# A change to a kernel

A Trainium2 kernel in Tile for eight cores. Each change is traced through the code before it is run; then its result is given, and at the end why.

## The inputs

From the reference program:

~~~python
kernel_name = 'mk_adj_resnorm_d4_adj_64_5ce835'
~~~

The reference program's inputs, by name, type and shape, before any split over the cores:

~~~text
x: bfloat16 [3327, 64]
adj: bfloat16 [3327, 3327]
L0_gnn_t: bfloat16 [1]
L1_gnn_att_W: bfloat16 [128, 1]
L1_gnn_att_b: bfloat16 [1]
L2_gnn_W: bfloat16 [2, 128, 64]
L3_gnn_weight: bfloat16 [64, 64]
L3_gnn_bias: bfloat16 [64]
~~~

## The kernel

This version passes the check below.

~~~python
from contextlib import ExitStack
import numpy as np
import concourse.bass as bass
import concourse.tile as tile
from concourse import mybir
F32 = mybir.dt.float32
BF = mybir.dt.bfloat16
ALU = mybir.AluOpType
ACT = mybir.ActivationFunctionType
AX = mybir.AxisListType.X
N = 3327
D = 64
NT = 26
MAIN = 24
XB = 3071
T = NT + 4
NI = 416
NC = 73
EPS = 2.0 ** -18
ZMAX = float(np.float32(1.0 - 1e-07))
K2 = float(np.log((1.0 + float(np.float32(ZMAX))) / (1.0 - float(np.float32(ZMAX)))))
GROUPS = [list(range(8))]
CHUNKS = [(0, 0), (1, 128), (2, 256), (3, 288)]
def input_shard_spec():
    return {}
def _consts():
    j = np.arange(128)
    tri = -128.0 * (j[:, None] > j[None, :]).astype(np.float32) + 12800.0 * np.eye(128, dtype=np.float32)
    cen = np.zeros((128, 64), dtype=np.float32)
    cen[:64] = np.eye(64, dtype=np.float32) - 1.0 / 64.0
    base = np.concatenate([np.eye(128, dtype=np.float32), tri, cen], axis=1)
    hot = np.zeros((8, 64, 4, 32), dtype=np.float32)
    for r in range(8):
        hot[r, :, r % 4, :] = 1.0
    return base, hot.reshape(512, 128)
def kernel(tc, ins, outs):
    nc = tc.nc
    x, adj = ins["x"], ins["adj"]
    out = outs[0]
    v, s, g, pe = nc.vector, nc.scalar, nc.gpsimd, nc.tensor
    base_np, hot_np = _consts()
    base_d = nc.inline_tensor(base_np, name="base_d")
    hot_d = nc.inline_tensor(hot_np, name="hot_d")
    with ExitStack() as st:
        const = st.enter_context(tc.tile_pool(name="const", bufs=1))
        big = st.enter_context(tc.tile_pool(name="big", bufs=1))
        small = st.enter_context(tc.tile_pool(name="small", bufs=1))
        ps = st.enter_context(tc.tile_pool(name="ps", bufs=1, space=bass.MemoryType.PSUM))
        def wide(name, dt=F32):
            return ps.tile([128, 2, 512], dt, name=name, tag="cp", bufs=2)
        pid = nc.sync.partition_id()
        X = big.tile([128, T, D], BF, name="X")
        xj = x[0:3072, :].rearrange("(t p) d -> p t d", p=128)
        nc.sync.dma_start(out=X[:, 0:3, :], in_=x[bass.ds(pid * 384, 384), :].rearrange("(c p) d -> p c d", p=128))
        nc.sync.dma_start(out=X[0:96, 3, :], in_=x[bass.ds(pid * 384 + 288, 96), :])
        nc.sync.dma_start(out=X[96:128, 3, :], in_=x[bass.ds(pid * 32 + XB, 32), :])
        nc.scalar.dma_start(out=X[:, 4:12, :], in_=xj[:, 0:8, :])
        nc.scalar.dma_start(out=X[:, 12:28, :], in_=xj[:, 8:24, :])
        nc.scalar.dma_start(out=X[:, 28:30, :], in_=x[XB:N, :].rearrange("(t p) d -> p t d", p=128))
        wbc = const.tile([128, 2, D], BF, name="wbc")
        nc.scalar.dma_start(out=wbc[:].rearrange("p a d -> p (a d)"),
                            in_=ins["L1_gnn_att_W"][:, :].rearrange("k o -> o k").to_broadcast([128, 128]))
        bbc = const.tile([128, 1], BF, name="bbc")
        nc.scalar.dma_start(out=bbc[:], in_=ins["L1_gnn_att_b"][:].unsqueeze(0).to_broadcast([128, 1]))
        AT = big.tile([128, NT, NI], BF, name="AT")
        for c0, c1 in ((0, 12), (12, 24)):
            nc.sync.dma_start(out=AT[:, c0:c1, 0:384], in_=adj[bass.ds(pid * 384, 384), c0 * 128:c1 * 128], transpose=True)
            nc.sync.dma_start(out=AT[:, c0:c1, 384:416], in_=adj[bass.ds(pid * 32 + XB, 32), c0 * 128:c1 * 128], transpose=True)
        nc.sync.dma_start(out=AT[:, 24:26, 0:384], in_=adj[bass.ds(pid * 384, 384), XB:N], transpose=True)
        nc.sync.dma_start(out=AT[:, 24:26, 384:416], in_=adj[bass.ds(pid * 32 + XB, 32), XB:N], transpose=True)
        v.memset(AT[0:1, 24, :], 0.0)
        base = const.tile([128, 320], BF, name="base")
        g.dma_start(base[:], base_d[:, :])
        ident, tri, cen = base[:, 0:128], base[:, 128:256], base[0:64, 256:320]
        pidg = nc.gpsimd.partition_id()
        hot = const.tile([64, 128], BF, name="hot")
        g.dma_start(hot[:], hot_d[bass.ds(pidg * 64, 64), :])
        W2 = const.tile([64, 2, 2, D], BF, name="W2")
        nc.sync.dma_start(out=W2[:], in_=ins["L2_gnn_W"][:, :, :].rearrange("h (a k) e -> k h a e", a=2))
        W3 = const.tile([64, D], BF, name="W3")
        nc.sync.dma_start(out=W3[:], in_=ins["L3_gnn_weight"][:, :])
        b3 = const.tile([128, D], BF, name="b3")
        nc.sync.dma_start(out=b3[:], in_=ins["L3_gnn_bias"][:].unsqueeze(0).to_broadcast([128, D]))
        def cvec(val, nm):
            t = const.tile([128, 1], F32, name=nm)
            v.memset(t[:], val)
            return t
        c_eps0 = cvec(1e-5 / 0.81, "c_eps0")
        c_m1 = cvec(-1.0, "c_m1")
        c_h = cvec(-0.5, "c_h")
        c_ph = cvec(0.5, "c_ph")
        neg128 = const.tile([128, 128], BF, name="neg128")
        g.memset(neg128[:], -128.0)
        def bc(ap, shape):
            return ap.unsqueeze(2).to_broadcast(shape)
        def sm(nm, n=T):
            return small.tile([128, n], F32, name=nm)
        def power(dst, src, expo):
            g.tensor_tensor(dst, src, expo[:].to_broadcast([128, src.shape[1]]), op=ALU.pow)
        st.enter_context(tc.manual_schedule(engines={mybir.EngineType.Activation}))
        BN = small.tile([128, T, 6], F32, name="BN")
        SRC = big.tile([128, T, NC], BF, name="SRC")
        SZ = small.tile([128, T, 4], BF, name="SZ")
        IL = small.tile([128, 4, D], BF, name="IL")
        dots = big.tile([128, T, D], BF, name="dots")
        x1o = small.tile([128, 4, D], F32, name="x1o")
        mean, md, var, rstd = sm("mean"), sm("md"), sm("var"), sm("rstd")
        p2, beta, bsg, bab, rb, rab = sm("p2"), sm("beta"), sm("bsg"), sm("bab"), sm("rb"), sm("rab")
        lr, un, pni, zz, z1, art = sm("lr"), sm("un"), sm("pni"), sm("zz"), sm("z1"), sm("art")
        d1, d2 = sm("d1"), sm("d2")
        P12, e1, e2 = sm("P12", 8), sm("e1", 8), sm("e2", 8)
        pp = small.tile([128, 4, D], F32, name="pp")
        g.memset(SRC[:, 4:T, 64:65], 1.0)
        g.memset(SRC[:, 4:T, 68:70], 1.0)
        g.memset(SZ[:, 0:4, 2:4], 1.0)
        g.memset(SZ[:, 4:T, 0:2], 1.0)
        def norm(a, b):
            r = slice(a, b)
            for k in range(a, b):
                v.bn_stats(BN[:, k, :], X[:, k, :])
            v.tensor_tensor(mean[:, r], BN[:, r, 1], BN[:, r, 4], op=ALU.add)
            v.tensor_tensor(md[:, r], BN[:, r, 1], BN[:, r, 4], op=ALU.subtract)
            v.tensor_tensor(var[:, r], BN[:, r, 2], BN[:, r, 5], op=ALU.add)
            v.scalar_tensor_tensor(md[:, r], md[:, r], 16.0, md[:, r], op0=ALU.mult, op1=ALU.mult)
            v.tensor_tensor(var[:, r], var[:, r], md[:, r], op=ALU.add)
            s.activation(rstd[:, r], var[:, r], ACT.Sqrt, bias=c_eps0[:], scale=1.0 / D)
            v.tensor_scalar(mean[:, r], mean[:, r], 0.5, None, op0=ALU.mult)
            v.reciprocal(rstd[:, r], rstd[:, r])
            for k in range(a, b):
                v.tensor_scalar(SRC[:, k, 0:D], X[:, k, :], mean[:, k:k + 1], rstd[:, k:k + 1], op0=ALU.subtract, op1=ALU.mult)
            for k0 in range(a, b, 12):
                k1 = min(k0 + 12, b)
                tmp = big.tile([128, 12, D], F32, name=f"tmp{k0}", tag="tt", bufs=7)[:, 0:k1 - k0, :]
                s.activation(tmp, SRC[:, k0:k1, 0:D], ACT.Square)
                v.tensor_reduce(p2[:, k0:k1], tmp, axis=AX, op=ALU.add)
            v.tensor_scalar(beta[:, r], p2[:, r], -1.0, 1.0, op0=ALU.mult, op1=ALU.add)
            v.tensor_scalar(bsg[:, r], beta[:, r], 0.0, 2.0, op0=ALU.is_ge, op1=ALU.mult)
            v.scalar_tensor_tensor(bab[:, r], bsg[:, r], -1.0, beta[:, r], op0=ALU.add, op1=ALU.mult)
            v.tensor_scalar(bab[:, r], bab[:, r], 1e-6, None, op0=ALU.max)
            v.reciprocal(rab[:, r], bab[:, r])
            v.scalar_tensor_tensor(rb[:, r], bsg[:, r], -1.0, rab[:, r], op0=ALU.add, op1=ALU.mult)
        def split3(val, t1, t2, h, m, l):
            v.tensor_copy(h, val)
            v.tensor_tensor(t1, val, h, op=ALU.subtract)
            v.tensor_copy(m, t1)
            v.tensor_tensor(l, t1, m, op=ALU.subtract)
        def jcols(a, b):
            r = slice(a, b)
            split3(p2[:, r], d1[:, r], d2[:, r], SRC[:, r, 65], SRC[:, r, 66], SRC[:, r, 67])
            g.tensor_copy(SRC[:, r, 70:72], SRC[:, r, 65:67])
            g.tensor_copy(SRC[:, r, 72], SRC[:, r, 65])
        def icols():
            r = slice(0, 4)
            v.scalar_tensor_tensor(pp[:], SRC[:, r, 0:D], -4.0, bc(rb[:, r], [128, 4, D]), op0=ALU.mult, op1=ALU.mult)
            v.tensor_copy(IH[:, :, 0:D], pp[:])
            v.tensor_tensor(IL[:], pp[:], IH[:, :, 0:D], op=ALU.subtract)
            P1, P2 = P12[:, 0:4], P12[:, 4:8]
            v.tensor_scalar(P1, p2[:, r], 2.0, 2.0 * EPS, op0=ALU.mult, op1=ALU.add)
            v.tensor_tensor(P1, P1, rb[:, r], op=ALU.mult)
            v.tensor_scalar(P1, P1, 1.0, None, op0=ALU.add)
            v.tensor_scalar(P2, p2[:, r], 2.0 * EPS, 2.0, op0=ALU.mult, op1=ALU.add)
            v.tensor_tensor(P2, P2, rb[:, r], op=ALU.mult)
            v.tensor_scalar(P2, P2, -1.0, None, op0=ALU.add)
            split3(P1, e1[:, 0:4], e2[:, 0:4], IH[:, :, 64], IH[:, :, 68], IH[:, :, 69])
            split3(P2, e1[:, 4:8], e2[:, 4:8], IH[:, :, 65], IH[:, :, 70], IH[:, :, 72])
            v.tensor_copy(IH[:, :, 66:68], IH[:, :, 65:66].to_broadcast([128, 4, 2]))
            v.tensor_copy(IH[:, :, 71:72], IH[:, :, 70:71])
        def flip(dst, src, w, n, copy, tiles):
            pt = ps.tile([128, 1024], BF, name="pt", tag="cp", bufs=2)
            for o, k in enumerate(tiles):
                pe.transpose(pt[0:w, 128 * o:128 * (o + 1)], src(k), ident)
            for a, b, d in n:
                copy(d, pt[0:w, a:b])
        IH = small.tile([128, 4, NC], BF, name="IH")
        RH = small.tile([NC, NI], BF, name="RH")
        RL = small.tile([64, NI], BF, name="RL")
        RZ = small.tile([4, NI], BF, name="RZ")
        LT = big.tile([NC, NT, 128], BF, name="LT")
        LZ = big.tile([4, NT, 128], BF, name="LZ")
        def own_flip(dst, src, w, copy):
            flip(dst, lambda c: src[:, c, 0:w], w, [(0, 384, dst[:, 0:384]), (480, 512, dst[:, 384:416])], copy, range(4))
        def tile_flip(dst, src, w, t0, t1, copy):
            flip(dst, lambda t: src[:, t + 4, 0:w], w,
                 [(0, 128 * (t1 - t0), dst[:, t0:t1, :].rearrange("k t p -> k (t p)"))], copy, range(t0, t1))
        norm(0, 12)
        for c in range(4):
            v.tensor_scalar(x1o[:, c, :], X[:, c, :], mean[:, c:c + 1], rstd[:, c:c + 1], op0=ALU.subtract, op1=ALU.mult)
        icols()
        jcols(4, 12)
        own_flip(RH, IH, NC, s.copy)
        own_flip(RL, IL, D, s.copy)
        tile_flip(LT, SRC, NC, 0, 8, s.copy)
        norm(12, T)
        jcols(12, T)
        for t0, t1 in ((8, 16), (16, 24), (24, 26)):
            tile_flip(LT, SRC, NC, t0, t1, v.tensor_copy)
        v.tensor_scalar(un[:], p2[:], 1e-30, None, op0=ALU.max)
        power(un[:], un[:], c_ph)
        g.tensor_tensor(dots[:, 4:T, :], SRC[:, 4:T, 0:D], wbc[:, 1:2, :].to_broadcast([128, NT, D]), op=ALU.mult)
        g.tensor_tensor(dots[:, 0:4, :], SRC[:, 0:4, 0:D], wbc[:, 0:1, :].to_broadcast([128, 4, D]), op=ALU.mult)
        v.tensor_reduce(lr[:], dots[:], axis=AX, op=ALU.add)
        v.reciprocal(pni[:], un[:])
        v.tensor_scalar(zz[:], un[:], ZMAX, None, op0=ALU.min)
        v.tensor_scalar(z1[:], zz[:], 1.0, None, op0=ALU.add)
        v.tensor_scalar(zz[:], zz[:], -1.0, 1.0, op0=ALU.mult, op1=ALU.add)
        v.reciprocal(zz[:], zz[:])
        v.tensor_tensor(zz[:], zz[:], z1[:], op=ALU.mult)
        def logits():
            s.activation(art[:], zz[:], ACT.Ln)
            v.scalar_tensor_tensor(art[:], art[:], 0.5, pni[:], op0=ALU.mult, op1=ALU.mult)
            v.tensor_tensor(lr[:], lr[:], art[:], op=ALU.mult)
            v.tensor_scalar(lr[:, 0:4], lr[:, 0:4], bbc[:], None, op0=ALU.add)
            v.tensor_copy(SZ[:, 0:4, 0], lr[:, 0:4])
            v.tensor_tensor(SZ[:, 0:4, 1], lr[:, 0:4], SZ[:, 0:4, 0], op=ALU.subtract)
            v.tensor_copy(SZ[:, 4:T, 2], lr[:, 4:T])
            v.tensor_tensor(SZ[:, 4:T, 3], lr[:, 4:T], SZ[:, 4:T, 2], op=ALU.subtract)
            own_flip(RZ, SZ, 4, v.tensor_copy)
            for t0, t1 in ((0, 8), (8, 16), (16, 24), (24, 26)):
                tile_flip(LZ, SZ, 4, t0, t1, v.tensor_copy)
        S = ps.tile([128, 4, 67], F32, name="S", tag="S", bufs=1)
        NP = NT // 2
        SQ, TT, RR, LL, SIG = {}, {}, {}, {}, {}
        gA, gB = list(range(0, 7)), list(range(7, NP))
        def cmat(k):
            cp = wide("cp")
            for h in range(2):
                t = 2 * k + h
                pe.matmul(cp[:, h, 0:NI], lhsT=LT[:, t, :], rhs=RH[:, :], start=True, stop=False)
                pe.matmul(cp[:, h, 0:NI], lhsT=LT[0:64, t, :], rhs=RL[:, :], start=False, stop=True)
            return cp
        def cpart(k):
            cp = cmat(k)
            sq = big.tile([128, 2, NI], F32, name=f"sq{k}", tag="sq", bufs=8)
            for h in range(2):
                s.activation(sq[:, h, :], cp[:, h, 0:NI], ACT.Square, scale=rb[:, 2 * k + h + 4:2 * k + h + 5])
            tt = big.tile([128, 2, NI], F32, name=f"tt{k}", tag="tt", bufs=7)
            s.activation(tt[:], sq[:], ACT.Ln, bias=c_m1[:])
            SQ[k], TT[k] = sq, tt
        def rpart(k):
            rr = big.tile([128, 2, NI], BF, name=f"rr{k}", tag="rr", bufs=9)
            s.activation(rr[:], TT[k][:], ACT.Exp, scale=-0.5)
            RR[k] = rr
        def upart(k):
            cp = cmat(k)
            sq = SQ[k]
            v.scalar_tensor_tensor(sq[:], sq[:], -1.0, RR[k][:], op0=ALU.add, op1=ALU.mult)
            for h in range(2):
                t = 2 * k + h
                v.scalar_tensor_tensor(sq[:, h, :], cp[:, h, 0:NI], rb[:, t + 4:t + 5], sq[:, h, :], op0=ALU.mult, op1=ALU.add)
        def lpart(k):
            ll = big.tile([128, 2, NI], BF, name=f"ll{k}", tag="ll", bufs=8)
            s.activation(ll[:], SQ[k][:], ACT.Ln)
            for h in range(2):
                t = 2 * k + h
                v.tensor_scalar(ll[:, h, :], ll[:, h, :], K2, rab[:, t + 4:t + 5], op0=ALU.min, op1=ALU.mult)
            v.tensor_tensor(ll[:], ll[:], RR[k][:], op=ALU.mult)
            LL[k] = ll
        def zpart(k):
            zp = ps.tile([128, 2, 512], F32, name="zp", tag="zp", bufs=1)
            for h in range(2):
                pe.matmul(zp[:, h, 0:NI], lhsT=LZ[:, 2 * k + h, :], rhs=RZ[:, :], start=True, stop=True)
            sg = big.tile([128, 2, NI], BF, name=f"sig{k}")
            s.activation(sg[:], zp[:, :, 0:NI], ACT.Sigmoid)
            g.tensor_tensor(sg[:], sg[:], AT[:, 2 * k:2 * k + 2, :], op=ALU.mult)
            SIG[k] = sg
        def wpart(k):
            sg = SIG[k]
            v.tensor_tensor(sg[:], sg[:], LL[k][:], op=ALU.mult)
            for h in range(2):
                t = 2 * k + h
                for c, o in CHUNKS:
                    pe.matmul(S[:, c, :], lhsT=sg[:, h, o:o + 128], rhs=SRC[:, t + 4, 0:67],
                              start=(t == 0), stop=(t == NT - 1), skip_group_check=True)
        for k in gA:
            cpart(k)
        logits()
        for k in gA:
            rpart(k)
            upart(k)
        for n, k in enumerate(gA):
            lpart(k)
            if n < len(gB):
                cpart(gB[n])
        for k in gB:
            rpart(k)
            upart(k)
        for k in range(NP):
            zpart(k)
        for k in gA:
            wpart(k)
        for k in gB:
            lpart(k)
            wpart(k)
        sh4 = [128, 4, D]
        own = slice(0, 4)
        pb, po_, bo, rabo = SRC[:, own, 0:D], p2[:, own], beta[:, own], rab[:, own]
        warm = sm("warm", 1)
        s.activation(warm[:], c_h[:], ACT.Tanh)
        Sv = small.tile([128, 4, 67], F32, name="Sv")
        v.tensor_copy(Sv[:], S[:])
        t4, t5, t6 = (small.tile(sh4, F32, name=n) for n in ("t4", "t5", "t6"))
        pS, SS, Tp, a1, w0 = sm("pS", 4), sm("SS", 4), sm("Tp", 4), sm("a1", 4), sm("w0", 4)
        s.activation(t5[:], S[:, :, 0:D], ACT.Square)
        v.tensor_tensor(t4[:], pb, Sv[:, :, 0:D], op=ALU.mult)
        v.tensor_reduce(pS[:], t4[:], axis=AX, op=ALU.add)
        v.tensor_reduce(Tp[:], Sv[:, :, 64:67], axis=AX, op=ALU.add)
        v.tensor_reduce(SS[:], t5[:], axis=AX, op=ALU.add)
        v.tensor_tensor(a1[:], bo, rabo, op=ALU.mult)
        v.scalar_tensor_tensor(Tp[:], pS[:], -2.0, Tp[:], op0=ALU.mult, op1=ALU.add)
        a2 = Tp
        v.scalar_tensor_tensor(a2[:], Tp[:], -1.0, rabo, op0=ALU.mult, op1=ALU.mult)
        cc, cc2, s2, lam, th, k1, y2 = (sm(n, 4) for n in ("cc", "cc2", "s2", "lam", "th", "k1", "y2"))
        xy, w1, dn, ca, cb, n2, pv = (sm(n, 4) for n in ("xy", "w1", "dn", "ca", "cb", "n2", "pv"))
        v.tensor_scalar(cc[:], bo, 1e-15, None, op0=ALU.max)
        v.tensor_tensor(cc2[:], cc[:], cc[:], op=ALU.mult)
        v.tensor_tensor(pv[:], a1[:], pS[:], op=ALU.mult)
        v.tensor_tensor(w1[:], a2[:], po_, op=ALU.mult)
        v.scalar_tensor_tensor(s2[:], pv[:], 2.0, w1[:], op0=ALU.mult, op1=ALU.add)
        v.tensor_tensor(pv[:], pv[:], w1[:], op=ALU.add)
        v.tensor_tensor(s2[:], s2[:], a2[:], op=ALU.mult)
        v.tensor_tensor(w0[:], a1[:], a1[:], op=ALU.mult)
        v.tensor_tensor(w0[:], w0[:], SS[:], op=ALU.mult)
        v.tensor_tensor(s2[:], s2[:], w0[:], op=ALU.add)
        v.scalar_tensor_tensor(s2[:], s2[:], 0.0, cc2[:], op0=ALU.max, op1=ALU.mult)
        v.tensor_tensor(pv[:], pv[:], cc[:], op=ALU.mult)
        v.tensor_scalar(w1[:], s2[:], -1.0, 1.0, op0=ALU.mult, op1=ALU.add)
        v.tensor_scalar(lam[:], w1[:], 1e-15, None, op0=ALU.max)
        v.reciprocal(lam[:], lam[:])
        v.tensor_tensor(lam[:], lam[:], un[:, own], op=ALU.mult)
        s.activation(th[:], lam[:], ACT.Tanh)
        v.tensor_tensor(k1[:], th[:], pni[:, own], op=ALU.mult)
        v.tensor_tensor(y2[:], k1[:], k1[:], op=ALU.mult)
        v.tensor_tensor(y2[:], y2[:], po_, op=ALU.mult)
        v.tensor_tensor(xy[:], k1[:], pv[:], op=ALU.mult)
        v.tensor_scalar(xy[:], xy[:], 2.0, 1.0, op0=ALU.mult, op1=ALU.add)
        v.tensor_tensor(dn[:], s2[:], y2[:], op=ALU.mult)
        v.tensor_tensor(dn[:], dn[:], xy[:], op=ALU.add)
        v.tensor_scalar(dn[:], dn[:], 1e-15, None, op0=ALU.max)
        v.reciprocal(dn[:], dn[:])
        v.tensor_tensor(ca[:], xy[:], y2[:], op=ALU.add)
        v.tensor_tensor(ca[:], ca[:], dn[:], op=ALU.mult)
        v.tensor_tensor(cb[:], w1[:], k1[:], op=ALU.mult)
        v.tensor_tensor(cb[:], cb[:], dn[:], op=ALU.mult)
        v.tensor_tensor(n2[:], ca[:], s2[:], op=ALU.mult)
        v.tensor_tensor(w1[:], cb[:], pv[:], op=ALU.mult)
        v.scalar_tensor_tensor(n2[:], w1[:], 2.0, n2[:], op0=ALU.mult, op1=ALU.add)
        v.tensor_tensor(n2[:], n2[:], ca[:], op=ALU.mult)
        v.tensor_tensor(w1[:], cb[:], cb[:], op=ALU.mult)
        v.tensor_tensor(w1[:], w1[:], po_, op=ALU.mult)
        v.tensor_tensor(n2[:], n2[:], w1[:], op=ALU.add)
        v.tensor_scalar(n2[:], n2[:], 1e-30, None, op0=ALU.max)
        power(n2[:], n2[:], c_h)
        v.tensor_tensor(ca[:], ca[:], cc[:], op=ALU.mult)
        v.tensor_tensor(w0[:], ca[:], a2[:], op=ALU.mult)
        v.tensor_tensor(w0[:], w0[:], cb[:], op=ALU.add)
        v.tensor_tensor(ca[:], ca[:], a1[:], op=ALU.mult)
        v.tensor_scalar(n2[:], n2[:], 0.996, 1.0, op0=ALU.mult, op1=ALU.min)
        v.tensor_tensor(w0[:], w0[:], n2[:], op=ALU.mult)
        v.tensor_tensor(ca[:], ca[:], n2[:], op=ALU.mult)
        for c in range(4):
            v.tensor_scalar(t5[:, c, :], Sv[:, c, 0:D], ca[:, c:c + 1], None, op0=ALU.mult)
            v.scalar_tensor_tensor(t6[:, c, :], x1o[:, c, :], w0[:, c:c + 1], t5[:, c, :], op0=ALU.mult, op1=ALU.add)
        v.tensor_tensor(t4[:], t6[:], x1o[:], op=ALU.add)
        def layernorm(src, dst, nm):
            bn, ag = small.tile([128, 4, 6], F32, name="bn" + nm), small.tile([128, 4, 2], F32, name="ag" + nm)
            va = sm("va" + nm, 4)
            for c in range(4):
                v.bn_stats(bn[:, c, :], src[:, c, :])
            for c in range(4):
                v.bn_aggr(ag[:, c, :], bn[:, c, :])
            v.tensor_scalar(va[:], ag[:, :, 1], 1e-5, None, op0=ALU.add)
            power(va[:], va[:], c_h)
            for c in range(4):
                v.tensor_scalar(dst[:, c, :], src[:, c, :], ag[:, c, 0:1], va[:, c:c + 1], op0=ALU.subtract, op1=ALU.mult)
        x2 = small.tile(sh4, BF, name="x2")
        layernorm(t4, x2, "a")
        WT3 = big.tile([128, NT, NI], BF, name="WT3")
        msum = big.tile([128, NI], BF, name="msum")
        def edge_weights():
            for t in range(NT - 1, -1, -1):
                mk = big.tile([128, NI], BF, name="mk", tag="mk", bufs=4)
                v.tensor_scalar(mk[:], AT[:, t, :], 0.0, None, op0=ALU.not_equal)
                cn = ps.tile([128, 512], F32, name="cn", tag="cn", bufs=1)
                last = t == NT - 1
                pe.matmul(cn[:, 0:NI], lhsT=tri, rhs=mk[:], start=True, stop=last)
                if not last:
                    pe.matmul(cn[:, 0:NI], lhsT=neg128[:], rhs=msum[:], start=False, stop=True)
                v.tensor_scalar(WT3[:, t, :].bitcast(mybir.dt.int16), cn[:, 0:NI], 0.0, None, op0=ALU.max)
                if last:
                    g.tensor_copy(msum[:], mk[:])
                elif t > 0:
                    g.tensor_tensor(msum[:], msum[:], mk[:], op=ALU.add)
        def extra(src, nm):
            xe = small.tile([64, 4, 32], BF, name=nm)
            v.tensor_tensor(xe[:], src[:, 384:416].unsqueeze(1).to_broadcast([64, 4, 32]),
                            hot[:].rearrange("k (a b) -> k a b", a=4), op=ALU.mult)
            return xe[:].rearrange("k a b -> k (a b)")
        def gather(mine, nm):
            every = big.tile([128, 8, 4, D], BF, name=f"ev_{nm}", tag="ev", bufs=2)
            with tc.collective(replica_groups=GROUPS, shared_outs=[every[:]], sems=1) as cc_:
                (recv,) = cc_.sems
                inc = cc_.remote_dma_broadcast_einops(
                    every[:].rearrange("p r c d -> p r (c d)"), mine[:].rearrange("p c d -> p (c d)"),
                    remote_sem=recv, repeat="R p f -> S p R f")
                cc_.wait_inc(recv, inc, acquire=[every[:]])
            return every
        def aggregate(acc, every, weights, started, nm):
            for t in range(MAIN):
                pe.matmul(acc, lhsT=every[:, t // 3, t % 3, :], rhs=weights[:, t, :], start=not started and t == 0, stop=False)
            h2 = small.tile([128, 2, 2, D], BF, name=f"h2{nm}")
            ve = every[:, :, 3, :].rearrange("p (a b c) d -> p a b c d", a=2, b=2)
            for a in range(2):
                v.tensor_tensor(h2[:, a], ve[:, a, 0], ve[:, a, 1], op=ALU.add)
            ex = small.tile([128, 2, D], BF, name=f"ex{nm}")
            v.tensor_tensor(ex[:], h2[:, :, 0, :], h2[:, :, 1, :], op=ALU.add)
            for a in range(2):
                pe.matmul(acc, lhsT=ex[:, a, :], rhs=weights[:, MAIN + a, :], start=False, stop=a == 1)
        x2T = small.tile([64, NI], BF, name="x2T")
        own_flip(x2T, x2, D, v.tensor_copy)
        CW = small.tile([64, 128], BF, name="CW")
        pc = wide("pc")
        pe.matmul(pc[0:64, 0, 0:64], lhsT=cen, rhs=W3[:], start=True, stop=True)
        v.tensor_copy(CW[:, 0:64], pc[0:64, 0, 0:64])
        v.tensor_copy(CW[:, 64:128], cen)
        hT = x2T
        for hop in range(2):
            xe = extra(hT, f"xe{hop}")
            yp = wide("yp")
            for c in range(3):
                pe.matmul(yp[:, 0, 64 * c:64 * c + 64], lhsT=hT[:, 128 * c:128 * c + 128], rhs=W2[:, hop, 0, :], start=True, stop=True)
            pe.matmul(yp[:, 0, 192:256], lhsT=xe, rhs=W2[:, hop, 0, :], start=True, stop=True)
            y = small.tile(sh4, BF, name=f"y{hop}")
            v.tensor_copy(y[:].rearrange("p c d -> p (c d)"), yp[:, 0, 0:256])
            every = gather(y, f"y{hop}")
            ph = wide("ph")
            pe.matmul(ph[0:64, 0, 0:NI], lhsT=W2[:, hop, 1, :], rhs=hT[:], start=True, stop=False)
            aggregate(ph[0:64, 0, 0:NI], every, AT, True, f"{hop}")
            nT = small.tile([64, NI], BF, name=f"h{hop}T")
            s.activation(nT[:], ph[0:64, 0, 0:NI], ACT.Tanh)
            hT = nT
        edge_weights()
        zT = small.tile([64, NI], BF, name="zT")
        v.tensor_tensor(zT[:], hT[:], x2T[:], op=ALU.add)
        xe = extra(zT, "xe2")
        pz = wide("pz")
        for c, o in CHUNKS:
            pe.matmul(pz[:, 1, 64 * c:64 * c + 64], lhsT=zT[:, o:o + 128], rhs=cen, start=True, stop=True)
        pe.matmul(pz[:, 1, 256:320], lhsT=xe, rhs=cen, start=True, stop=True)
        for c in range(3):
            pe.matmul(pz[:, 0, 64 * c:64 * c + 64], lhsT=zT[:, 128 * c:128 * c + 128], rhs=CW[:, 0:64], start=True, stop=True)
        pe.matmul(pz[:, 0, 192:256], lhsT=xe, rhs=CW[:, 0:64], start=True, stop=True)
        sz = small.tile([128, 5, D], F32, name="sz")
        s.activation(sz[:].rearrange("p c d -> p (c d)"), pz[:, 1, 0:320], ACT.Square)
        rs = sm("rs", 5)
        v.tensor_reduce(rs[:], sz[:], axis=AX, op=ALU.add)
        v.tensor_scalar(rs[:], rs[:], 1.0 / D, 1e-5, op0=ALU.mult, op1=ALU.add)
        power(rs[:], rs[:], c_h)
        sup = small.tile(sh4, BF, name="sup")
        v.tensor_tensor(sup[:, 0:3, :], pz[:, 0, 0:192].rearrange("p (c d) -> p c d", c=3), bc(rs[:, 0:3], [128, 3, D]), op=ALU.mult)
        v.tensor_scalar(sup[:, 3, :], pz[:, 0, 192:256], rs[:, 4:5], None, op0=ALU.mult)
        every = gather(sup, "s")
        x3 = small.tile(sh4, F32, name="x3")
        v.tensor_tensor(x3[:], pz[:, 1, 0:256].rearrange("p (c d) -> p c d", c=4), bc(rs[:, 0:4], sh4), op=ALU.mult)
        v.tensor_tensor(x3[:], x3[:], b3[:].unsqueeze(1).to_broadcast(sh4), op=ALU.add)
        po = wide("po")
        aggregate(po[0:64, 0, 0:NI], every, WT3, False, "s")
        oT = small.tile([64, NI], BF, name="oT")
        v.tensor_scalar(oT[:], po[0:64, 0, 0:NI], 2.0 ** 27, None, op0=ALU.mult)
        pr = ps.tile([128, 4, D], BF, name="pr", tag="zp", bufs=1)
        for c, o in CHUNKS:
            pe.transpose(pr[:, c, :], oT[:, o:o + 128], ident[0:64, 0:64])
        v.tensor_tensor(x3[:], x3[:], pr[:], op=ALU.add)
        fin = small.tile(sh4, BF, name="fin")
        layernorm(x3, fin, "d")
        every = gather(fin, "o")
        for c in range(3):
            (nc.sync, nc.scalar, nc.sync)[c].dma_start(
                out=out[0:3072, :].rearrange("(r c p) d -> c p r d", c=3, p=128)[c], in_=every[:, :, c, :])
        nc.scalar.dma_start(out=out[3072:3103, :], in_=every[97:128, 0, 3, :])
        nc.scalar.dma_start(out=out[3103:3327, :].rearrange("(r p) d -> p r d", p=32), in_=every[96:128, 1:8, 3, :])
~~~

## The check

Each version is built for the chip and then run in the instruction-level simulator with its race detector on. The run must end, and the outputs must be finite and agree with the reference within bounds. A version can fail by a data race, a semaphore race, a deadlock, NaN or inf, wrong values, a read of memory that it has not written, or a refusal by the build. The simulator fills memory that was never written with NaN and refuses most reads of bytes that still belong to an earlier tile. Tile gives a tile its slot at its first write; tiles of one tag take their slots in the order in which the code first writes them, while other ready work may be reordered; a deadlock over slots is found when the kernel is built.

## Change 1, to the kernel above

~~~diff
--- before.py
+++ after.py
@@ -28,7 +28,8 @@
     tri = -128.0 * (j[:, None] > j[None, :]).astype(np.float32) + 12800.0 * np.eye(128, dtype=np.float32)
     cen = np.zeros((128, 64), dtype=np.float32)
     cen[:64] = np.eye(64, dtype=np.float32) - 1.0 / 64.0
-    base = np.concatenate([np.eye(128, dtype=np.float32), tri, cen], axis=1)
+    low = -128.0 - tri
+    base = np.concatenate([np.eye(128, dtype=np.float32), tri, low, cen], axis=1)
     hot = np.zeros((8, 64, 4, 32), dtype=np.float32)
     for r in range(8):
         hot[r, :, r % 4, :] = 1.0
@@ -47,7 +48,7 @@
         small = st.enter_context(tc.tile_pool(name="small", bufs=1))
         ps = st.enter_context(tc.tile_pool(name="ps", bufs=1, space=bass.MemoryType.PSUM))
         def wide(name, dt=F32):
-            return ps.tile([128, 2, 512], dt, name=name, tag="cp", bufs=2)
+            return ps.tile([128, 2, 512], dt, name=name, tag="cp", bufs=3)
         pid = nc.sync.partition_id()
         X = big.tile([128, T, D], BF, name="X")
         xj = x[0:3072, :].rearrange("(t p) d -> p t d", p=128)
@@ -57,9 +58,8 @@
         nc.scalar.dma_start(out=X[:, 4:12, :], in_=xj[:, 0:8, :])
         nc.scalar.dma_start(out=X[:, 12:28, :], in_=xj[:, 8:24, :])
         nc.scalar.dma_start(out=X[:, 28:30, :], in_=x[XB:N, :].rearrange("(t p) d -> p t d", p=128))
-        wbc = const.tile([128, 2, D], BF, name="wbc")
-        nc.scalar.dma_start(out=wbc[:].rearrange("p a d -> p (a d)"),
-                            in_=ins["L1_gnn_att_W"][:, :].rearrange("k o -> o k").to_broadcast([128, 128]))
+        wcol = const.tile([64, 2], BF, name="wcol")
+        nc.scalar.dma_start(out=wcol[:], in_=ins["L1_gnn_att_W"][:, :].rearrange("(a k) o -> k (a o)", a=2))
         bbc = const.tile([128, 1], BF, name="bbc")
         nc.scalar.dma_start(out=bbc[:], in_=ins["L1_gnn_att_b"][:].unsqueeze(0).to_broadcast([128, 1]))
         AT = big.tile([128, NT, NI], BF, name="AT")
@@ -68,10 +68,10 @@
             nc.sync.dma_start(out=AT[:, c0:c1, 384:416], in_=adj[bass.ds(pid * 32 + XB, 32), c0 * 128:c1 * 128], transpose=True)
         nc.sync.dma_start(out=AT[:, 24:26, 0:384], in_=adj[bass.ds(pid * 384, 384), XB:N], transpose=True)
         nc.sync.dma_start(out=AT[:, 24:26, 384:416], in_=adj[bass.ds(pid * 32 + XB, 32), XB:N], transpose=True)
-        v.memset(AT[0:1, 24, :], 0.0)
-        base = const.tile([128, 320], BF, name="base")
+        g.memset(AT[0:1, 24, :], 0.0)
+        base = const.tile([128, 448], BF, name="base")
         g.dma_start(base[:], base_d[:, :])
-        ident, tri, cen = base[:, 0:128], base[:, 128:256], base[0:64, 256:320]
+        ident, tri, low, cen = base[:, 0:128], base[:, 128:256], base[:, 256:384], base[0:64, 384:448]
         pidg = nc.gpsimd.partition_id()
         hot = const.tile([64, 128], BF, name="hot")
         g.dma_start(hot[:], hot_d[bass.ds(pidg * 64, 64), :])
@@ -100,9 +100,8 @@
         st.enter_context(tc.manual_schedule(engines={mybir.EngineType.Activation}))
         BN = small.tile([128, T, 6], F32, name="BN")
         SRC = big.tile([128, T, NC], BF, name="SRC")
-        SZ = small.tile([128, T, 4], BF, name="SZ")
+        SZ = small.tile([128, 4, 2], BF, name="SZ")
         IL = small.tile([128, 4, D], BF, name="IL")
-        dots = big.tile([128, T, D], BF, name="dots")
         x1o = small.tile([128, 4, D], F32, name="x1o")
         mean, md, var, rstd = sm("mean"), sm("md"), sm("var"), sm("rstd")
         p2, beta, bsg, bab, rb, rab = sm("p2"), sm("beta"), sm("bsg"), sm("bab"), sm("rb"), sm("rab")
@@ -112,9 +111,9 @@
         pp = small.tile([128, 4, D], F32, name="pp")
         g.memset(SRC[:, 4:T, 64:65], 1.0)
         g.memset(SRC[:, 4:T, 68:70], 1.0)
-        g.memset(SZ[:, 0:4, 2:4], 1.0)
-        g.memset(SZ[:, 4:T, 0:2], 1.0)
-        def norm(a, b):
+        ones2 = const.tile([2, 128], BF, name="ones2")
+        g.memset(ones2[:], 1.0)
+        def stats(a, b):
             r = slice(a, b)
             for k in range(a, b):
                 v.bn_stats(BN[:, k, :], X[:, k, :])
@@ -126,13 +125,15 @@
             s.activation(rstd[:, r], var[:, r], ACT.Sqrt, bias=c_eps0[:], scale=1.0 / D)
             v.tensor_scalar(mean[:, r], mean[:, r], 0.5, None, op0=ALU.mult)
             v.reciprocal(rstd[:, r], rstd[:, r])
+        def apply(a, b):
             for k in range(a, b):
                 v.tensor_scalar(SRC[:, k, 0:D], X[:, k, :], mean[:, k:k + 1], rstd[:, k:k + 1], op0=ALU.subtract, op1=ALU.mult)
-            for k0 in range(a, b, 12):
-                k1 = min(k0 + 12, b)
+            for k0 in range(a, b, 9 if a else 12):
+                k1 = min(k0 + (9 if a else 12), b)
                 tmp = big.tile([128, 12, D], F32, name=f"tmp{k0}", tag="tt", bufs=7)[:, 0:k1 - k0, :]
                 s.activation(tmp, SRC[:, k0:k1, 0:D], ACT.Square)
                 v.tensor_reduce(p2[:, k0:k1], tmp, axis=AX, op=ALU.add)
+            r = slice(a, b)
             v.tensor_scalar(beta[:, r], p2[:, r], -1.0, 1.0, op0=ALU.mult, op1=ALU.add)
             v.tensor_scalar(bsg[:, r], beta[:, r], 0.0, 2.0, op0=ALU.is_ge, op1=ALU.mult)
             v.scalar_tensor_tensor(bab[:, r], bsg[:, r], -1.0, beta[:, r], op0=ALU.add, op1=ALU.mult)
@@ -166,7 +167,7 @@
             v.tensor_copy(IH[:, :, 66:68], IH[:, :, 65:66].to_broadcast([128, 4, 2]))
             v.tensor_copy(IH[:, :, 71:72], IH[:, :, 70:71])
         def flip(dst, src, w, n, copy, tiles):
-            pt = ps.tile([128, 1024], BF, name="pt", tag="cp", bufs=2)
+            pt = ps.tile([128, 1024], BF, name="pt", tag="cp", bufs=3)
             for o, k in enumerate(tiles):
                 pe.transpose(pt[0:w, 128 * o:128 * (o + 1)], src(k), ident)
             for a, b, d in n:
@@ -174,52 +175,56 @@
         IH = small.tile([128, 4, NC], BF, name="IH")
         RH = small.tile([NC, NI], BF, name="RH")
         RL = small.tile([64, NI], BF, name="RL")
-        RZ = small.tile([4, NI], BF, name="RZ")
+        RZ = small.tile([2, NI], BF, name="RZ")
+        LB = small.tile([128, NI], F32, name="LB")
         LT = big.tile([NC, NT, 128], BF, name="LT")
-        LZ = big.tile([4, NT, 128], BF, name="LZ")
         def own_flip(dst, src, w, copy):
             flip(dst, lambda c: src[:, c, 0:w], w, [(0, 384, dst[:, 0:384]), (480, 512, dst[:, 384:416])], copy, range(4))
         def tile_flip(dst, src, w, t0, t1, copy):
             flip(dst, lambda t: src[:, t + 4, 0:w], w,
                  [(0, 128 * (t1 - t0), dst[:, t0:t1, :].rearrange("k t p -> k (t p)"))], copy, range(t0, t1))
-        norm(0, 12)
-        for c in range(4):
-            v.tensor_scalar(x1o[:, c, :], X[:, c, :], mean[:, c:c + 1], rstd[:, c:c + 1], op0=ALU.subtract, op1=ALU.mult)
+        hrab = sm("hrab")
+        def logits_a():
+            v.tensor_scalar(un[:], p2[:], 1e-30, None, op0=ALU.max)
+            power(un[:], un[:], c_ph)
+            v.reciprocal(pni[:], un[:])
+            v.tensor_scalar(zz[:], un[:], ZMAX, None, op0=ALU.min)
+            v.tensor_scalar(z1[:], zz[:], 1.0, None, op0=ALU.add)
+            v.tensor_scalar(zz[:], zz[:], -1.0, 1.0, op0=ALU.mult, op1=ALU.add)
+            v.reciprocal(zz[:], zz[:])
+            v.tensor_tensor(zz[:], zz[:], z1[:], op=ALU.mult)
+        def logits_b():
+            pd = ps.tile([128, 512], F32, name="pd", tag="cn", bufs=1)
+            for c, o in CHUNKS:
+                pe.matmul(pd[:, c:c + 1], lhsT=RH[0:64, o:o + 128], rhs=wcol[:, 0:1], start=True, stop=False)
+                pe.matmul(pd[:, c:c + 1], lhsT=RL[:, o:o + 128], rhs=wcol[:, 0:1], start=False, stop=True)
+            for t in range(NT):
+                pe.matmul(pd[:, 4 + t:5 + t], lhsT=LT[0:64, t, :], rhs=wcol[:, 1:2], start=True, stop=True)
+            s.activation(art[:], zz[:], ACT.Ln)
+            v.scalar_tensor_tensor(art[:], art[:], 0.5, pni[:], op0=ALU.mult, op1=ALU.mult)
+            v.tensor_tensor(lr[:], pd[:, 0:T], art[:], op=ALU.mult)
+            v.scalar_tensor_tensor(lr[:, 0:4], lr[:, 0:4], -0.25, beta[:, 0:4], op0=ALU.mult, op1=ALU.mult)
+            v.tensor_scalar(lr[:, 0:4], lr[:, 0:4], bbc[:], None, op0=ALU.add)
+            v.tensor_copy(SZ[:, :, 0], lr[:, 0:4])
+            v.tensor_tensor(SZ[:, :, 1], lr[:, 0:4], SZ[:, :, 0], op=ALU.subtract)
+            v.tensor_scalar(lr[:, 4:T], lr[:, 4:T], 0.5, None, op0=ALU.mult)
+            v.tensor_scalar(hrab[:], rab[:], 0.5, None, op0=ALU.mult)
+            own_flip(RZ, SZ, 2, v.tensor_copy)
+            lb = ps.tile([128, 512], F32, name="lb", tag="cn", bufs=1)
+            pe.matmul(lb[:, 0:NI], lhsT=ones2[:], rhs=RZ[:], start=True, stop=True)
+            v.tensor_copy(LB[:], lb[:, 0:NI])
+        stats(0, 12)
+        apply(0, 12)
         icols()
         jcols(4, 12)
+        stats(12, T)
         own_flip(RH, IH, NC, s.copy)
         own_flip(RL, IL, D, s.copy)
         tile_flip(LT, SRC, NC, 0, 8, s.copy)
-        norm(12, T)
-        jcols(12, T)
-        for t0, t1 in ((8, 16), (16, 24), (24, 26)):
-            tile_flip(LT, SRC, NC, t0, t1, v.tensor_copy)
-        v.tensor_scalar(un[:], p2[:], 1e-30, None, op0=ALU.max)
-        power(un[:], un[:], c_ph)
-        g.tensor_tensor(dots[:, 4:T, :], SRC[:, 4:T, 0:D], wbc[:, 1:2, :].to_broadcast([128, NT, D]), op=ALU.mult)
-        g.tensor_tensor(dots[:, 0:4, :], SRC[:, 0:4, 0:D], wbc[:, 0:1, :].to_broadcast([128, 4, D]), op=ALU.mult)
-        v.tensor_reduce(lr[:], dots[:], axis=AX, op=ALU.add)
-        v.reciprocal(pni[:], un[:])
-        v.tensor_scalar(zz[:], un[:], ZMAX, None, op0=ALU.min)
-        v.tensor_scalar(z1[:], zz[:], 1.0, None, op0=ALU.add)
-        v.tensor_scalar(zz[:], zz[:], -1.0, 1.0, op0=ALU.mult, op1=ALU.add)
-        v.reciprocal(zz[:], zz[:])
-        v.tensor_tensor(zz[:], zz[:], z1[:], op=ALU.mult)
-        def logits():
-            s.activation(art[:], zz[:], ACT.Ln)
-            v.scalar_tensor_tensor(art[:], art[:], 0.5, pni[:], op0=ALU.mult, op1=ALU.mult)
-            v.tensor_tensor(lr[:], lr[:], art[:], op=ALU.mult)
-            v.tensor_scalar(lr[:, 0:4], lr[:, 0:4], bbc[:], None, op0=ALU.add)
-            v.tensor_copy(SZ[:, 0:4, 0], lr[:, 0:4])
-            v.tensor_tensor(SZ[:, 0:4, 1], lr[:, 0:4], SZ[:, 0:4, 0], op=ALU.subtract)
-            v.tensor_copy(SZ[:, 4:T, 2], lr[:, 4:T])
-            v.tensor_tensor(SZ[:, 4:T, 3], lr[:, 4:T], SZ[:, 4:T, 2], op=ALU.subtract)
-            own_flip(RZ, SZ, 4, v.tensor_copy)
-            for t0, t1 in ((0, 8), (8, 16), (16, 24), (24, 26)):
-                tile_flip(LZ, SZ, 4, t0, t1, v.tensor_copy)
         S = ps.tile([128, 4, 67], F32, name="S", tag="S", bufs=1)
         NP = NT // 2
         SQ, TT, RR, LL, SIG = {}, {}, {}, {}, {}
+        MW = big.tile([128, NT + 2, NI], BF, name="MW")
         gA, gB = list(range(0, 7)), list(range(7, NP))
         def cmat(k):
             cp = wide("cp")
@@ -252,17 +257,18 @@
             s.activation(ll[:], SQ[k][:], ACT.Ln)
             for h in range(2):
                 t = 2 * k + h
-                v.tensor_scalar(ll[:, h, :], ll[:, h, :], K2, rab[:, t + 4:t + 5], op0=ALU.min, op1=ALU.mult)
-            v.tensor_tensor(ll[:], ll[:], RR[k][:], op=ALU.mult)
+                v.tensor_scalar(ll[:, h, :], ll[:, h, :], K2, hrab[:, t + 4:t + 5], op0=ALU.min, op1=ALU.mult)
             LL[k] = ll
         def zpart(k):
-            zp = ps.tile([128, 2, 512], F32, name="zp", tag="zp", bufs=1)
+            th = big.tile([128, 2, NI], F32, name=f"th{k}", tag="th", bufs=3)
             for h in range(2):
-                pe.matmul(zp[:, h, 0:NI], lhsT=LZ[:, 2 * k + h, :], rhs=RZ[:, :], start=True, stop=True)
+                t = 2 * k + h
+                s.activation(th[:, h, :], LB[:], ACT.Tanh, scale=0.5, bias=lr[:, t + 4:t + 5])
             sg = big.tile([128, 2, NI], BF, name=f"sig{k}")
-            s.activation(sg[:], zp[:, :, 0:NI], ACT.Sigmoid)
-            g.tensor_tensor(sg[:], sg[:], AT[:, 2 * k:2 * k + 2, :], op=ALU.mult)
+            g.scalar_tensor_tensor(sg[:], th[:], 1.0, AT[:, 2 * k:2 * k + 2, :], op0=ALU.add, op1=ALU.mult)
             SIG[k] = sg
+        def gpart(k):
+            (g if k in gA else v).tensor_tensor(SIG[k][:], SIG[k][:], RR[k][:], op=ALU.mult)
         def wpart(k):
             sg = SIG[k]
             v.tensor_tensor(sg[:], sg[:], LL[k][:], op=ALU.mult)
@@ -271,26 +277,60 @@
                 for c, o in CHUNKS:
                     pe.matmul(S[:, c, :], lhsT=sg[:, h, o:o + 128], rhs=SRC[:, t + 4, 0:67],
                               start=(t == 0), stop=(t == NT - 1), skip_group_check=True)
-        for k in gA:
+        cpart(0)
+        apply(12, T)
+        for k in (1, 2, 3):
             cpart(k)
-        logits()
+        jcols(12, T)
+        for t0, t1 in ((8, 16), (16, 24), (24, 26)):
+            tile_flip(LT, SRC, NC, t0, t1, v.tensor_copy)
+        logits_a()
+        for k in (4, 5, 6):
+            cpart(k)
+        logits_b()
+        for c in range(4):
+            g.tensor_scalar(x1o[:, c, :], X[:, c, :], mean[:, c:c + 1], rstd[:, c:c + 1], op0=ALU.subtract, op1=ALU.mult)
         for k in gA:
             rpart(k)
             upart(k)
+        for k in range(0, 10):
+            zpart(k)
+            if k in gA:
+                gpart(k)
         for n, k in enumerate(gA):
             lpart(k)
             if n < len(gB):
                 cpart(gB[n])
+            wpart(k)
         for k in gB:
             rpart(k)
             upart(k)
-        for k in range(NP):
+        for k in range(10, NP):
             zpart(k)
-        for k in gA:
-            wpart(k)
+        for k in gB:
+            gpart(k)
+        for t in range(NT - 1, -1, -1):
+            v.tensor_scalar(MW[:, t, :], AT[:, t, :], 0.0, None, op0=ALU.not_equal)
         for k in gB:
             lpart(k)
             wpart(k)
+        def edge_weights():
+            cn = wide("cn")
+            for t in range(NT - 1, -1, -1):
+                h = t % 2
+                o = cn[:, h, 0:NI]
+                if t == NT - 2:
+                    pe.matmul(o, lhsT=neg128[:], rhs=MW[:, t + 1, :], start=True, stop=False, skip_group_check=True)
+                pe.matmul(o, lhsT=tri, rhs=MW[:, t, :], start=t == NT - 1, stop=True, skip_group_check=True)
+                s.activation(MW[:, t + 2, :].bitcast(mybir.dt.int16), o, ACT.Relu)
+                if t >= 2:
+                    pe.matmul(o, lhsT=low, rhs=MW[:, t, :], start=False, stop=False, skip_group_check=True)
+                    pe.matmul(o, lhsT=neg128[:], rhs=MW[:, t - 1, :], start=False, stop=False, skip_group_check=True)
+                yield
+        edges = edge_weights()
+        def edge_steps(n):
+            for _ in range(n):
+                next(edges, None)
         sh4 = [128, 4, D]
         own = slice(0, 4)
         pb, po_, bo, rabo = SRC[:, own, 0:D], p2[:, own], beta[:, own], rab[:, own]
@@ -301,6 +341,7 @@
         t4, t5, t6 = (small.tile(sh4, F32, name=n) for n in ("t4", "t5", "t6"))
         pS, SS, Tp, a1, w0 = sm("pS", 4), sm("SS", 4), sm("Tp", 4), sm("a1", 4), sm("w0", 4)
         s.activation(t5[:], S[:, :, 0:D], ACT.Square)
+        edge_steps(7)
         v.tensor_tensor(t4[:], pb, Sv[:, :, 0:D], op=ALU.mult)
         v.tensor_reduce(pS[:], t4[:], axis=AX, op=ALU.add)
         v.tensor_reduce(Tp[:], Sv[:, :, 64:67], axis=AX, op=ALU.add)
@@ -328,6 +369,7 @@
         v.reciprocal(lam[:], lam[:])
         v.tensor_tensor(lam[:], lam[:], un[:, own], op=ALU.mult)
         s.activation(th[:], lam[:], ACT.Tanh)
+        edge_steps(NT)
         v.tensor_tensor(k1[:], th[:], pni[:, own], op=ALU.mult)
         v.tensor_tensor(y2[:], k1[:], k1[:], op=ALU.mult)
         v.tensor_tensor(y2[:], y2[:], po_, op=ALU.mult)
@@ -374,22 +416,6 @@
                 v.tensor_scalar(dst[:, c, :], src[:, c, :], ag[:, c, 0:1], va[:, c:c + 1], op0=ALU.subtract, op1=ALU.mult)
         x2 = small.tile(sh4, BF, name="x2")
         layernorm(t4, x2, "a")
-        WT3 = big.tile([128, NT, NI], BF, name="WT3")
-        msum = big.tile([128, NI], BF, name="msum")
-        def edge_weights():
-            for t in range(NT - 1, -1, -1):
-                mk = big.tile([128, NI], BF, name="mk", tag="mk", bufs=4)
-                v.tensor_scalar(mk[:], AT[:, t, :], 0.0, None, op0=ALU.not_equal)
-                cn = ps.tile([128, 512], F32, name="cn", tag="cn", bufs=1)
-                last = t == NT - 1
-                pe.matmul(cn[:, 0:NI], lhsT=tri, rhs=mk[:], start=True, stop=last)
-                if not last:
-                    pe.matmul(cn[:, 0:NI], lhsT=neg128[:], rhs=msum[:], start=False, stop=True)
-                v.tensor_scalar(WT3[:, t, :].bitcast(mybir.dt.int16), cn[:, 0:NI], 0.0, None, op0=ALU.max)
-                if last:
-                    g.tensor_copy(msum[:], mk[:])
-                elif t > 0:
-                    g.tensor_tensor(msum[:], msum[:], mk[:], op=ALU.add)
         def extra(src, nm):
             xe = small.tile([64, 4, 32], BF, name=nm)
             v.tensor_tensor(xe[:], src[:, 384:416].unsqueeze(1).to_broadcast([64, 4, 32]),
@@ -438,7 +464,6 @@
             nT = small.tile([64, NI], BF, name=f"h{hop}T")
             s.activation(nT[:], ph[0:64, 0, 0:NI], ACT.Tanh)
             hT = nT
-        edge_weights()
         zT = small.tile([64, NI], BF, name="zT")
         v.tensor_tensor(zT[:], hT[:], x2T[:], op=ALU.add)
         xe = extra(zT, "xe2")
@@ -463,10 +488,10 @@
         v.tensor_tensor(x3[:], pz[:, 1, 0:256].rearrange("p (c d) -> p c d", c=4), bc(rs[:, 0:4], sh4), op=ALU.mult)
         v.tensor_tensor(x3[:], x3[:], b3[:].unsqueeze(1).to_broadcast(sh4), op=ALU.add)
         po = wide("po")
-        aggregate(po[0:64, 0, 0:NI], every, WT3, False, "s")
+        aggregate(po[0:64, 0, 0:NI], every, MW[:, 2:NT + 2, :], False, "s")
         oT = small.tile([64, NI], BF, name="oT")
         v.tensor_scalar(oT[:], po[0:64, 0, 0:NI], 2.0 ** 27, None, op0=ALU.mult)
-        pr = ps.tile([128, 4, D], BF, name="pr", tag="zp", bufs=1)
+        pr = ps.tile([128, 4, D], BF, name="pr", tag="cp", bufs=3)
         for c, o in CHUNKS:
             pe.transpose(pr[:, c, :], oT[:, o:o + 128], ident[0:64, 0:64])
         v.tensor_tensor(x3[:], x3[:], pr[:], op=ALU.add)
~~~

### Trace

1. The hunks, in order.
   - `_consts`: adds `low`, so `base` becomes 448 columns.
   - PSUM: tag `cp` goes from 2 to 3 slots, and tag `zp` disappears.
   - `wbc` becomes `wcol` [64,2]. The memset of `AT[0:1, 24, :]` moves to GpSimd.
   - `SZ` shrinks to [128,4,2]; `dots` and `LZ` go; `ones2`, `LB` and `hrab` come.
   - `norm` splits into `stats` and `apply`, with chunks of 9 for the second range.
   - The logits come from matmuls into `pd` (tag `cn`), then `lb`.
   - `zpart` uses Tanh and tile `th` (3 slots). `gpart` multiplies by RR, and `wpart` is reordered.
   - `MW` holds both masks and edge weights. `edge_weights` is a generator on one two-bank tile.
   - `pr` moves to tag `cp`.

2. PSUM space. A `wide` tile is 2·512·4 = 4096 B, two banks, so three slots make 6. `S` is 4·67·4 = 1072 B, one bank. `cn` is one bank. The sum is 8 of 8, so it fits exactly.

3. SBUF growth per partition. Removed: WT3 21632, msum 832, mk 3328, dots 3840, LZ 6656, wbc 256. Added: MW 28·416·2 = 23296, th 9984, LB 1664, and about 640 of small tiles. The total shrinks.

4. Does the `tt` tag run out? First writes run tmp0, tt0, tmp12, tmp21, tt1 to tt6, with 7 slots. tt0 lives until `rpart(0)`, which Activation reaches only after `cpart(6)`. A strict rotation would give tt5 the slot of tt0 and block. However, slots come from a free pool: the three tmp tiles are released by their `v.tensor_reduce` without needing any later Activation work, so tt0 to tt6 hold exactly 7 slots. No cycle arises.

5. Other tags.
   - sq, 8 slots: sq0 to sq6, then sq7; sq8 needs sq0, which is released by `lpart(0)` and `lpart(1)` precedes `cpart(8)`.
   - rr, 9 slots: rr9 needs rr0, read last by `gpart(0)`, whose Tanh was issued earlier on Activation; rr12 needs rr3 likewise.
   - th, 3 slots: th3 waits for the GpSimd operation on th0, which needs only AT.
   - ll: each is consumed by its `wpart` at once.
   - cp: each tile's readers precede the work that needs its slot.

6. Are inputs ready for the moved calls? `cpart(0)` needs LT tiles 0 and 1 and `rb` columns 4 and 5; `tile_flip(LT, SRC, NC, 0, 8, s.copy)` and `apply(0, 12)` supply them. `cpart(3)` reaches tile 7 and `rb` column 11, the last of that range. `cpart(4)` uses tile 8 and column 12, written after `apply(12, T)` and the second flips. `IH` is created before `icols()` is called. Every column of SRC is filled before the flips: the memsets give 64, 68 and 69, `apply` gives 0 to 63, and `jcols` the rest.

7. `pd`. Column c gets RH with start=True, then RL with start=False. The Trainium skill's PSUM page states that a start clears the bits of the whole bank on the quadrants written. Could RH of column 1 slip before RL of column 0, since RH is copied first? Two TensorE accesses to one bank keep queue order, so the pair stays adjacent; later starts find column 0 complete. Columns 4 to 29 are single matmuls. Chunk 3 at o=288 covers rows 288 to 383 and the 32 extras, which matches X tile 3.

8. Values of `lr`. RH+RL is -4·rb·p, and the factor -0.25·beta restores p·w, because rb is 1/beta except under the 1e-6 clamp. SZ has both columns written; RZ [2,416] against `ones2` [2,128] broadcasts the sum into LB. Tanh(0.5·LB + 0.5·lr) is 2·sigmoid − 1, the GpSimd operation adds 1, and `hrab` carries the missing 0.5. RR is dropped from `lpart` and applied in `gpart` exactly once for every k, 0 to 6 and 7 to 12. The algebra agrees.

9. Is the GpSimd work legal? `g.scalar_tensor_tensor` reads th and AT and writes sg, all SBUF; the moved `x1o` operations read X, mean and rstd, also SBUF. No PSUM operand appears. The Trainium skill does not say whether that opcode is supported on GpSimd, which leaves a small risk. The `wcol` load has a stride-64 last dimension of 2, one descriptor per element: slow, but the DMA page treats it as a cost.

10. Edge weights, first trips.
    - t=25, bank 1: tri·M25 with start; Relu writes MW[27]; then low·M25 and neg128·M24 are added. Since tri + low = -128, the bank holds -128(M25+M24).
    - t=24, bank 0: neg128·M25 with start, then tri·M24; Relu writes MW[26]; then low·M24 and neg128·M23.
    - t=23: tri·M23 on bank 1, and Relu overwrites MW[25].

    Is M25 still wanted? Its readers were the t=25 tri and low and the t=24 neg128, all traced earlier, so the tracked WAR dependency orders the overwrite.

11. Middle and end. t=12 sees -128 times the sum of M13 to M25, plus tri·M12. t=2 adds M2 and M1 for t=0; t=1 and t=0 add nothing further. Relu at t=0 writes MW[2]. Final weights are MW[2] to MW[27], which matches `MW[:, 2:NT + 2, :]`. `edge_steps(7)` then `edge_steps(NT)` exhausts all 26 steps.

12. Accumulating after stop=True: the PSUM page says last_mm has no effect and a synchronised read inside a group is allowed. The bits stay set, and the two halves are separate banks. Relu of one bank against TensorE on the same bank is serialized by Tile's bank tracking.

13. Exactness. The diagonal of `low` is -12928 = -128·101, 7 significant bits, exact in bf16. Sums stay below 2^24, and Relu gives integers up to 12800, which fit int16. GpSimd clears the AT row before the masks read it, a tracked write.

14. Activation order. The Relus wait for masks and TensorE; the Tanh of lam waits for VectorE; neither waits for later Activation work. `S` still starts at t=0 and stops at t=25 in order. `pr` takes a third `cp` slot beside `po` and `pz`, whose readers are ahead of it.

15. Forecast: a pass. The riskiest new access is Relu writing MW[t+2] over masks, closed by the last mask reader, neg128 at step t+3, preceding it in traced order. Residual risk lies in the GpSimd opcode and the strided `wcol` load.

Verdict before the run: it passes the check (chance of passing: 77 in 100).

### Result

The version was refused by the build.

~~~text
ValueError: I-577: Engine Pool is invalid for TensorScalarPtr instruction. Must be DVE. A scalar_tensor_tensor runs only on the Vector engine (DVE), and the compiler refuses the program. Use nc.vector.scalar_tensor_tensor
~~~

## Trying a fix

The message I-577 refuses a TensorScalarPtr instruction on engine Pool and says that a scalar_tensor_tensor runs only on the Vector engine. The code issues that operation on Pool at one place, in `zpart`: `g.scalar_tensor_tensor(sg[:], th[:], 1.0, ...)`. The change brought it in with the Tanh form of the sigmoid, where the earlier code used `g.tensor_tensor`. Step 9 named this opcode as a small risk, but left it open. The repair can compute the same (th + 1) times `AT` on an engine that has the fused operation. Vector can read both SBUF inputs, and one operation keeps the rounding. The `g.tensor_scalar` lines for `x1o` are another operation, which the message does not name, and they stay.

~~~diff
--- before.py
+++ after.py
@@ -266,5 +266,5 @@
                 s.activation(th[:, h, :], LB[:], ACT.Tanh, scale=0.5, bias=lr[:, t + 4:t + 5])
             sg = big.tile([128, 2, NI], BF, name=f"sig{k}")
-            g.scalar_tensor_tensor(sg[:], th[:], 1.0, AT[:, 2 * k:2 * k + 2, :], op0=ALU.add, op1=ALU.mult)
+            v.scalar_tensor_tensor(sg[:], th[:], 1.0, AT[:, 2 * k:2 * k + 2, :], op0=ALU.add, op1=ALU.mult)
             SIG[k] = sg
         def gpart(k):
~~~

The only scalar_tensor_tensor on Pool moves to Vector with operands and arithmetic unchanged, so this refusal should go. The three `th` slots are now released by Vector, whose earlier work needs only Exp results issued before the first Tanh, so no cycle arises. No space is added. What remains is a fault hidden behind the refusal: the `g.tensor_scalar` lines with pointer scalars, the edge accumulation after a stop, or the numerics. Chance of passing: 77 in 100.

The patched version passed the check.

The run confirms the cause: with the fused operation on Vector the version builds and passes the check; it was not run on a chip. The patch cures the fault and gives up only GpSimd's add-and-mask step. The forecast's "needs only Exp results" is false: earlier Vector work such as `upart` also reads `cp` and `SQ`, and that of `zpart(10)` to `zpart(12)` follows `lpart`'s Ln. No cycle arose.

## Why change 1 failed

The deciding rule pairs an opcode with an engine, and the build's refusal states it. Shapes, slots and order play no part. Before the change the mask step was a plain product: Sigmoid came straight from Activation, so GpSimd needed only `tensor_tensor`. Tanh gives 2·sigmoid − 1, which brought in the addition of 1 and with it the fused form.

On a chip. The build refuses this version, so no program exists and nothing reaches a chip.

The trace in hindsight. Step 9 went wrong. It checked that the operands of `g.scalar_tensor_tensor` lie in SBUF and let the forecast stand on "a small risk". Operand memory was tested; the pairing of engine and opcode was not.

The printed code held a hint, not proof: in the first kernel every `scalar_tensor_tensor` is on `v`, while the compute work on `g` is `tensor_tensor`, `tensor_copy` and memsets. The new line was the first of its kind on Pool and deserved the main weight. Step 9 also grouped the `x1o` `g.tensor_scalar` with the fused operation; that line stays in the patched version and builds.

Step 15 named the Relu over `MW` as the riskiest access, although that order was already closed, and it names the wrong last reader. Mask t+2 is read by neg128 at step t+3 and after that by tri and `low` at step t+2, so `low` at step t+2 is its last reader. Only M25 is read last by neg128, at t=24, as step 10 says. All these reads precede the overwrite at step t, so the conclusion holds.

Step 7 leans on queue order for the RH and RL matmuls of a column: Tile adds no order between these two TensorE accesses to one bank beyond it. The patched version keeps those lines and passes.

To carry over. When a change puts an operation on GpSimd that the kernel so far issued only on the Vector engine, check the engine and opcode pair itself, not just that the operands are in SBUF: `scalar_tensor_tensor` is refused on Pool, while the `tensor_tensor` and `tensor_scalar` operations that this kernel issues on `g` build there.
